# A change to a kernel

A Trainium2 kernel in raw Bass. Each change is traced through the code before it is run; then its result is given, and at the end why.

## The inputs

From the reference program:

~~~python
kernel_name = 'mk_xattn_ffn_d4_seqx_r4_3cb82f'
~~~

The reference program's inputs, by name, type and shape:

~~~text
x: float32 [8, 256, 256]
ctx_1024: float32 [8, 256, 256]
mask_BxSxS2_ik1: int32 [8, 256, 256]
L0_xattn_Wq: float32 [256, 256]
L0_xattn_bq: float32 [256]
L0_xattn_Wk: float32 [256, 256]
L0_xattn_bk: float32 [256]
L0_xattn_Wv: float32 [256, 256]
L0_xattn_bv: float32 [256]
L0_xattn_Wo: float32 [256, 256]
L0_xattn_bo: float32 [256]
L0_ffn_W1: float32 [1024, 256]
L0_ffn_b1: float32 [1024]
L0_ffn_W2: float32 [256, 1024]
L0_ffn_b2: float32 [256]
L1_xattn_ln_g: float32 [256]
L1_xattn_ln_b: float32 [256]
L1_xattn_Wq: float32 [256, 1024]
L1_xattn_Wkv: float32 [256, 2048]
L1_xattn_Wm: float32 [256, 1024]
L1_xattn_Wo: float32 [1024, 256]
L1_xattn_bo: float32 [256]
L1_ffn_gate_w1: float32 [256, 256]
L1_ffn_gate_b1: float32 [256]
L1_ffn_gate_w2: float32 [8, 256]
L1_ffn_gate_b2: float32 [8]
L1_ffn_W1: float32 [1024, 256]
L1_ffn_b1: float32 [1024]
L1_ffn_W2: float32 [256, 1024]
L1_ffn_b2: float32 [256]
L1_ffn_TW1: float32 [8, 1024, 256]
L1_ffn_Tb1: float32 [8, 1024]
L1_ffn_TW2: float32 [8, 256, 1024]
L1_ffn_Tb2: float32 [8, 256]
L2_xattn_Wq: float32 [256, 256]
L2_xattn_bq: float32 [256]
L2_xattn_Wk: float32 [256, 256]
L2_xattn_bk: float32 [256]
L2_xattn_Wv: float32 [256, 256]
L2_xattn_bv: float32 [256]
L2_xattn_Wg: float32 [256, 256]
L2_xattn_bg: float32 [256]
L2_xattn_Wo: float32 [256, 256]
L2_xattn_bo: float32 [256]
L2_ffn_sg: float32 [704, 256]
L2_ffn_su: float32 [704, 256]
L2_ffn_sd: float32 [256, 704]
L2_ffn_rg: float32 [7, 704, 256]
L2_ffn_ru: float32 [7, 704, 256]
L2_ffn_rd: float32 [7, 256, 704]
L2_ffn_wr: float32 [7, 256]
L2_ffn_rb: float32 [7]
L3_xattn_w_cq: float32 [256]
L3_xattn_b_cq: float32 []
L3_xattn_w_c: float32 [256]
L3_xattn_b_c: float32 []
L3_xattn_w_q: float32 [256]
L3_xattn_b_q: float32 []
L3_xattn_W_l: float32 [256, 1024]
L3_xattn_b_l: float32 [256]
L3_ffn_norm_weight: float32 [256]
L3_ffn_gate_w: float32 [8, 256]
L3_ffn_w1: float32 [8, 512, 256]
L3_ffn_b1: float32 [8, 512]
L3_ffn_w2: float32 [8, 256, 512]
L3_ffn_b2: float32 [8, 256]
~~~

## The kernel

This version passes the check below. Parts that the changes do not touch are left out, as marked.

~~~python
from contextlib import ExitStack
import concourse.bass as bass
from concourse import mybir
F32 = mybir.dt.float32
F32R = mybir.dt.float32r
BF16 = mybir.dt.bfloat16
I32 = mybir.dt.int32
U32 = mybir.dt.uint32
ALU = mybir.AluOpType
ACT = mybir.ActivationFunctionType
AX = mybir.AxisListType
P = 128
B, S, D = 8, 256, 256
TOK = B * S
NT = TOK // P
TPB = S // P
GROUP = NT // 2
KD = D // P
# ... lines 19 to 27 left out
NE = 8
# ... lines 29 to 42 left out
def semaphores(nc, ctx, stage, names):
    names = names.split()
    free = sorted(nc.free_semaphores)
    first = next(n for n in free if all(n + i in free for i in range(len(names))))
    sems = [nc.alloc_semaphore(f"{stage}_{n}", first + i) for i, n in enumerate(names)]
    def end():
        nc.all_engine_barrier(sems_to_clear=range(first, first + len(sems)))
        for s in sems:
            nc.release_semaphore(s)
    ctx.callback(end)
    return sems
def x_tile(sh, t):
    return sh.X[:, bass.ds(t * D, D)]
def x_batch(sh, b):
    return sh.X[:, bass.ds(b * TPB * D, TPB * D)]
def tiles(ap, n=TPB):
    return ap.rearrange("p (t d) -> p t d", t=n)
def over_tiles(ap, n=TPB):
    return ap.unsqueeze(1).to_broadcast([P, n, ap.shape[1]])
def layernorm_vector(dve, sh, src, dst, stats, stats_ready, rstd_ready, normed, b, eps=LN_EPS, per=1, k=0, n=TPB):
    layernorm_statistics(dve, sh, src, stats, stats_ready, b, eps, per, k, n)
    layernorm_apply(dve, sh, src, dst, rstd_ready, normed, b, per, k, n)
def layernorm_statistics(dve, sh, src, stats, stats_ready, b, eps=LN_EPS, per=1, k=0, n=TPB):
    for t in range(n):
        ins = dve.bn_stats(sh.bn6[:, t, :], src(t))
    ins.then_inc(stats, 1)
    dve.wait_ge(stats, b * (3 * per) + 3 * k + 1)
    dve.sem_inc(stats, 1)
    for t in range(n):
        ins = dve.bn_aggr(sh.mv[:, t, :], sh.bn6[:, t, :])
# ... lines 73 to 75 left out
def layernorm_apply(dve, sh, src, dst, rstd_ready, normed, b, per=1, k=0, n=TPB):
    dve.wait_ge(rstd_ready, b * per + k + 1)
    for t in range(n):
        ins = dve.tensor_scalar(dst[:, t, :], src(t), sh.mv[:, t, 0:1], sh.rstd[:, t:t + 1], ALU.subtract, ALU.mult)
    ins.then_inc(normed, 1)
def layernorm_pool(pool, sh, stats_ready, rstd_ready, k, n=TPB):
    pool.wait_ge(stats_ready, k + 1)
    pool.tensor_tensor(sh.rstd[:, 0:n], sh.var[:, 0:n], sh.minus_half[:, 0:n], ALU.pow).then_inc(rstd_ready, 1)
def transpose_batch(pe, sh, out, src, n_rows=TPB, n_cols=KD):
# ... lines 85 to 88 left out
def product(pe, out, lhsT, rhs):
    n = len(lhsT)
    for k in range(n):
        ins = pe.matmul(out, lhsT[k], rhs[k], start=(k == 0), stop=(k == n - 1))
    return ins
# ... lines 94 to 98 left out
        ins = pe.matmul(out, lhsT[k][1], rhs[k][0], start=False, stop=(k == n - 1))
    return ins
def stage_start(nc, sh, d):
    with ExitStack() as ctx:
        zeroed, made = semaphores(nc, ctx, "st", "zeroed made")
        block = ctx.enter_context(nc.Block())
        @block.gpsimd
        def _(pool):
            pool.memset(sh.ident[:], 0.0).then_inc(zeroed, 1)
            pool.wait_ge(zeroed, 1)
            pool.affine_select(out=sh.ident[:], in_=sh.ident[:], compare_op=ALU.not_equal, fill=1.0, base=0,
# ... lines 110 to 114 left out
            pool.tensor_copy(sh.ident16[:], sh.ident[:]).then_inc(made, 1)
            pool.wait_ge(made, 5)
def layer0_ffn(nc, sh, ctx):
    def sb(name, shape, dt=F32):
        return ctx.enter_context(nc.sbuf_tensor("b_" + name, shape, dt))
    ff = Shared()
    ff.w, ff.wq = sb("w", [P, 2, KD * F0]), sb("wq", [P, 2, KD * F0], BF16)
# ... lines 122 to 134 stand in the diff
        sp.dma_start(dst, d[name]).then_inc(ff.w_loaded, 16)
def ffn_sum_weights(dve, ff, k):
    dve.wait_ge(ff.w_loaded, 4 * 16)
# ... lines 138 to 141 left out
def ffn_scale_weights(dve, sh, ff):
    dve.wait_ge(ff.total_ps, 1)
    dve.tensor_scalar(ff.wscale[:], sh.bank[0][:, 0:2], 1.0 / (D * F0), QEPS, ALU.mult, ALU.max).then_inc(ff.chain, 1)
    dve.wait_ge(ff.chain, 2)
    dve.reciprocal(ff.winv[:], ff.wscale[:]).then_inc(ff.chain, 1)
    dve.wait_ge(ff.chain, 3)
    for k in range(2):
        dve.tensor_scalar(ff.w[:, k], ff.w[:, k], ff.winv[:, k:k + 1], ROUND, ALU.mult, ALU.add).then_inc(ff.chain, 1)
def ffn_ternary(dve, ff, k, bounded, ready):
    dve.wait_ge(ff.chain, 5)
    dve.tensor_scalar(ff.w[:, k], ff.w[:, k], ROUND, 1.0, ALU.subtract, ALU.min).then_inc(bounded, 1)
    dve.wait_ge(bounded, 1)
    dve.tensor_scalar(ff.wq[:, k], ff.w[:, k], -1.0, None, ALU.max).then_inc(ready, 1)
def ffn_quantize(dve, wscale, b, x, absmax, inv, scale, k, rounded, steps, ready):
    dve.tensor_reduce(absmax[:], x[:], AX.X, ALU.max, apply_absolute_value=True).then_inc(steps, 1)
    dve.wait_ge(steps, b * 4 + 1)
    dve.tensor_scalar(absmax[:], absmax[:], QEPS, None, ALU.max).then_inc(steps, 1)
    dve.wait_ge(steps, b * 4 + 2)
    dve.tensor_scalar(scale[:], absmax[:], wscale[:, k:k + 1], 1.0 / QB, ALU.mult, ALU.mult)
    dve.reciprocal(inv[:], absmax[:]).then_inc(steps, 1)
    dve.wait_ge(steps, b * 4 + 3)
    dve.tensor_scalar(inv[:], inv[:], QB, None, ALU.mult).then_inc(steps, 1)
    dve.wait_ge(steps, b * 4 + 4)
    for t in range(TPB):
        dve.tensor_scalar(rounded[:, t], x[:, t], inv[:, t:t + 1], ROUND, ALU.mult, ALU.add).then_inc(ready, 1)
def ffn_statistics(dve, sh, ff, b):
    layernorm_statistics(dve, sh, lambda t: x_tile(sh, b * TPB + t), ff.stats, ff.stats_ready, b)
# ... lines 169 to 175 stand in the diff
    pool.tensor_scalar(rounded[:, t], rounded[:, t], ROUND + QB, ROUND - QB - 1.0, ALU.min, ALU.max).then_inc(ready, 1)
def ffn_take_in(pool, sh, ff, b):
    layernorm_pool(pool, sh, ff.stats_ready, ff.rstd_ready, b)
    for t in range(TPB):
        ffn_clamp(pool, ff, b, ff.xr, t, ff.xr_rounded, ff.xr_ready)
def ffn_integers(act, ff, b, rounded, q, rounded_ready, ready):
    for t in range(TPB):
        act.wait_ge(rounded_ready, b * TPB + t + 1)
        act.activation(q[:, t], rounded[:, t], ACT.Identity, bias=ff.unround[:, 0:1]).then_inc(ready, 1)
def stage_l0(nc, sh, d):
    with ExitStack() as ctx:
        ff = layer0_ffn(nc, sh, ctx)
        l0_attention(nc, sh, d, ff)
        l0_ffn(nc, sh, d, ff)
def l0_attention(nc, sh, d, ff):
    with ExitStack() as ctx:
        def sb(name, shape, dt=F32):
            return ctx.enter_context(nc.sbuf_tensor("a_" + name, shape, dt))
# ... lines 194 to 202 left out
        mask, lowered = sb("mask", [P, TPB, S], I32), sb("lowered", [P, 2, TPB * S])
        xn, xnT = sb("xn", [P, TPB, D]), sb("xnT", [P, 2, KD, S], F32R)
# ... lines 205 to 211 left out
        (kq_loaded, wv_loaded, wo_loaded, w_high, w_ready, bias_ready, v_cleared, first_x_loaded, x_loaded, ctx_loaded, mask_loaded, lowered_ready,
         ctx_high, ctx_ready, stats, stats_ready, rstd_ready, xn_ready, job_ps, job_high, q_bias_ready, job_ready, v_high, v_ready,
         s_ps, s_read, max_ready, exp_ready, rsums_ready, probs_ready, probsT_ps, probsT_high, probsT_ready, values_ps, att_ready,
         bo_added, x_done) = semaphores(
# ... lines 216 to 219 left out
        bank, psum = sh.bank, sh.psum
# ... lines 221 to 226 left out
        SLOTS = {0: ("turn", 0), 1: ("out", 0), 2: ("v", 0), 3: ("kq", 0), 4: ("kq", 1), 6: ("kq", 2), 7: ("kq", 3)}
# ... lines 228 to 493 left out
        def _(pe):
# ... lines 495 to 539 left out
            def turn(U):
# ... lines 541 to 569 left out
            for U in range(UNITS + 1):
                if U < UNITS:
                    turn(U)
# ... lines 573 to 582 left out
def l0_ffn(nc, sh, d, ff):
    with ExitStack() as ctx:
        def sb(name, shape, dt=F32):
            return ctx.enter_context(nc.sbuf_tensor("b_" + name, shape, dt))
        KF = F0 // P
        wq, wscale, b1, b2 = ff.wq, ff.wscale, ff.b1, ff.b2
# ... lines 589 to 680 stand in the diff
                    for c in range(KD):
                        at = (t * KD + c) * P
# ... lines 683 to 695 stand in the diff
                        ins = pe.transpose(hqT_p[t][:].bitcast(BF16)[:, c * P:(c + 1) * P], hq[:, t, c * P:(c + 1) * P], sh.ident16[:])
                    ins.then_inc(ff.hqT_ps, 1)
                pe.wait_ge(ff.out_read, b)
                for t in range(TPB):
                    pe.wait_ge(ff.hqT_ready, b * TPB + t + 1)
# ... lines 701 to 716 stand in the diff
            return ctx.enter_context(nc.sbuf_tensor("c_" + name, shape, dt))
        SK = 2 * S
        KC = SK // P
        HR = H // 2
        MR = HR * DH1 // P
# ... lines 722 to 726 left out
        w_stage = sb("w_stage", [P, 2, 4, KD, P])
        w_split = sb("w_split", [P, 2, 4, KD, MR * P], F32R)
# ... lines 729 to 731 left out
        x1, xn = sb("x1", [P, TPB, D]), sb("xn", [P, TPB, D])
# ... lines 733 to 739 left out
        w_loaded = semaphores(nc, ctx, "c", "w_loaded0 w_loaded1")
        (s_loaded, w_high, w_ready, ctx_loaded, ctx_high, ctx_ready, x_high, x_ready, stats, stats_ready,
         rstd_ready, xn_ready, xnT_ready, job_ps, job_high, job_ready, mem_ready, first_turned, s_ps, max_ready, exp_ready, rsums_ready, probs_ready,
         probsT_ps, probsT_high, probsT_ready, values_ps, other_ready, att_ready, x_done) = semaphores(
            nc, ctx, "c", "s_loaded w_high w_ready ctx_loaded ctx_high ctx_ready x_high x_ready stats stats_ready "
            "rstd_ready xn_ready xnT_ready job_ps job_high job_ready mem_ready first_turned s_ps max_ready exp_ready rsums_ready probs_ready "
            "probsT_ps probsT_high probsT_ready values_ps other_ready att_ready x_done")
        bank, psum = sh.bank, sh.psum
# ... lines 748 to 751 left out
        SLOTS = {(0, 1): ("v", 2), (1, 0): ("v", 3), (1, 1): ("kx", 0), (2, 1): ("q", 0), (3, 0): ("km", 0), (3, 1): ("out", 0),
# ... lines 753 to 756 left out
        def plan(kind, n, r, where, slot=None):
# ... lines 758 to 869 left out
        def _(dve):
# ... lines 871 to 886 left out
            def add_out(n):
                _, t, r, where, _, _ = jobs[n]
                b, half = r % B, r // B
                ps = bank[where][:, 0:D]
                if turn_of(n) is not None:
                    dve.wait_ge(xnT_ready, KD * turn_of(n) + t + 1)
                if r < 0:
                    dve.wait_ge(job_ready, n)
                    dve.sem_inc(job_ready, 1)
                    return
                dve.wait_ge(job_ps, n + 1)
                xt = x_tile(sh, b * TPB + t)
                if half == 0:
                    dve.tensor_tensor(xt, xt, ps, ALU.add).then_inc(job_ready, 1)
                    dve.wait_ge(job_ready, n + 1)
                    dve.tensor_tensor(xt, xt, bo[:], ALU.add).then_inc(x_done, 1)
                else:
                    dve.wait_ge(x_done, b * TPB + t + 1)
                    dve.tensor_tensor(xt, xt, ps, ALU.add).then_inc(job_ready, 1)
# ... lines 906 to 1079 left out
        def _(pe):
# ... lines 1081 to 1144 left out
            def turn(U):
# ... lines 1146 to 1189 left out
def stage_l1_ffn(nc, sh, d):
    with ExitStack() as ctx:
        def sb(name, shape, dt=F32):
            return ctx.enter_context(nc.sbuf_tensor("d_" + name, shape, dt))
# ... lines 1194 to 1209 left out
        xn = m1[:, 0, 0:2].rearrange("p a (b d) -> p (a b) d", d=D)
# ... lines 1211 to 1222 left out
        bank = sh.bank
# ... lines 1224 to 1382 left out
def stage_l2_attention(nc, sh, d):
    with ExitStack() as ctx:
        def sb(name, shape, dt=F32):
            return ctx.enter_context(nc.sbuf_tensor("e_" + name, shape, dt))
# ... lines 1387 to 1389 left out
        xn = sb("xn", [P, 2 * TPB, D])
        v, probs, xo = [sb(n, [P, 2, TPB, D]) for n in ("v", "probs", "xo")]
        ctxT, xnT, qT, kT, gate, probsT, att = [sb(n, [P, 2, KD, S]) for n in ("ctxT", "xnT", "qT", "kT", "gate", "probsT", "att")]
        negmax, sums, rsums = sb("negmax", [P, 2, TPB]), sb("sums", [P, 2, TPB]), sb("rsums", [P, 2, TPB])
        w_loaded, bias_ready, stats, stats_ready, rstd_ready, xn_ready = semaphores(
# ... lines 1395 to 1402 left out
        g_p, s_p, probsT_p, att_p, out_p = xnT_p, k_p, v_p, q_p, xnT_p
# ... lines 1404 to 1502 left out
        def _(pe):
# ... lines 1504 to 1521 left out
            def do_pair(i, last):
# ... lines 1523 to 1550 left out
                for a in range(2):
# ... lines 1552 to 1555 left out
                    ins.then_inc(out_ps[a], 1)
# ... lines 1557 to 1563 left out
def experts(nc, sh, d, tag, layer, width, gated):
    with ExitStack() as ctx:
        def sb(name, shape, dt=F32):
            return ctx.enter_context(nc.sbuf_tensor(f"{tag}_{name}", shape, dt))
        NR = E2 if gated else E3
        OWN, LAST = (7, 9) if gated else (0, 0)
        TILES = (2 * TOK + NR * (P - 1)) // P
        ALL = OWN + TILES + LAST
        SLOTS = 2 if gated else 4
        SEQ = NR + (2 if gated else 0)
        XB, YB = 4, 4
        NC = -(-width // P)
        NIN = 2 if gated else 1
        WIN, WCOLS = NIN * KD * width, NIN * KD * width + NC * D
        PER = NIN * width
        HW = NC * P
        w_stage = sb("w_stage", [P, WCOLS])
        w_split = sb("w_split", [P, SLOTS, 2, WCOLS], F32R)
        wr, small = sb("wr", [P, KD, NE]), sb("small", [P, NE])
        if not gated:
            nw, b2, wtsT = sb("nw", [P, KD]), sb("b2", [NE, D]), sb("wtsT", [NE, TOK])
            ms, rms = sb("ms", [P, GROUP]), sb("rms", [P, GROUP])
            b1, b1_rows = sb("b1", [P, NE, NC]), sb("b1_rows", [P, NE, NC * P])
            square = b1_rows[:, 0:NE // 2].rearrange("p e (t d) -> p (e t) d", d=D)
            wt1, wt2, wts = sb("wt1", [P, NT, NE]), sb("wt2", [P, NT, NE]), sb("wts", [P, NT, NE])
        iota_i, iota, iota_t = sb("iota_i", [P, TILES], I32), sb("iota", [P, NE]), sb("iota_t", [P, TILES])
        tri, same, mask = sb("tri", [P, P]), sb("same", [P, NE]), sb("mask", [P, P + NE])
        upto = sb("upto", [P, NE, NE])
        xn = sb("xn", [P, NT, D])
        xnT = sb("xnT", [P, 2, KD, TOK], F32R)
        wr_split = sb("wr_split", [P, KD, 2, NE], F32R)
        logits, top, topi, topf = sb("logits", [P, NT, NE]), sb("top", [P, NT, 8]), sb("topi", [P, NT, 8], U32), sb("topf", [P, NT, 8])
        dl, rw1, rw2 = sb("dl", [P, NT]), sb("rw1", [P, NT]), sb("rw2", [P, NT])
# ... lines 1597 to 1602 stand in the diff
        xs, xT = sb("xs", [P, XB, D]), sb("xT", [P, 2, 2, D], F32R)
        act_out, h = sb("act_out", [P, 2, 832 if gated else HW]), sb("h", [P, 2, HW])
        hT = sb("hT", [P, 2, 2, HW], F32R)
        y = sb("y", [P, YB, D])
        spare = w_stage[:, 0:NT * D] if gated else b1_rows[:].rearrange("p e w -> p (e w)")
# ... lines 1608 to 1619 stand in the diff
        scattered, gathered = sh.scattered[layer], sh.gathered[layer]
        bank = sh.bank
        turned_p, y_p = bank[5], [bank[6], bank[7]]
        route_p = bank[5]
        SMALL = [(wr, layer + "_wr"), (small, layer + "_small")] + ([] if gated else [(nw, layer + "_nw"), (b2, layer + "_b2")])
        n_small = len(SMALL) + (0 if gated else 1)
        N_IN = 3 if gated else 1
        COMBINE_AT = {ALL - 4: 0, ALL - 3: 1, ALL - 2: 2}
        HT_PARTS = 2 if gated else 1
        def routed(n):
            return OWN <= n < OWN + TILES
        def own_tile(n):
            return n if n < OWN else n - TILES
# ... lines 1633 to 1636 left out
        def _(sp):
            def load_weights(s):
                if s:
                    sp.wait_ge(w_ready, s)
                at = (s - 1) % NE if gated else s
                sp.dma_start(w_stage[:], d[layer + "_w"][:, at, 0:WCOLS]).then_inc(w_loaded, 16)
            for dst, name in SMALL:
                sp.dma_start(dst[:], d[name]).then_inc(s_loaded, 16)
            if not gated:
                sp.dma_start(b1[:], d[layer + "_w"][:, :, WCOLS:WCOLS + NC]).then_inc(s_loaded, 16)
# ... lines 1647 to 1651 left out
            for s in range(2, SEQ):
                load_weights(s)
        @block.gpsimd
        def _(pool):
# ... lines 1656 to 1658 left out
            for g in range(NT // GROUP):
                layernorm_pool(pool, sh, stats_ready, rstd_ready, g, n=GROUP)
                if not gated:
                    pool.wait_ge(ms_ready, g + 1)
# ... lines 1663 to 1678 stand in the diff
                split(1)
            pool.wait_ge(sh.zeroed, 16)
            pool.wait_ge(route_ready, 1)
            for t in range(NT):
                for k in range(2):
                    pool.indirect_dma_start(out=sh.x_sorted[:, :], out_offset=bass.IndirectOffsetOnAxis(ap=dest[:, k, t:t + 1], axis=0),
                                            in_=xn[:, t], in_offset=None).then_inc(scattered, 16)
            pool.wait_ge(table_ready, 1)
            for s in range(1 if gated else 2, SEQ):
                split(s)
            pool.wait_ge(w_ready, SEQ)
            for i in range(YB):
                pool.wait_ge(y_stored[i], 16 * len(range(i, TILES, YB)))
            for t in range(NT):
                for k, into in enumerate((xn, y_second)):
# ... lines 1694 to 1697 left out
        def _(dve):
            def statistics(g):
                layernorm_statistics(dve, sh, lambda t: x_tile(sh, g * GROUP + t), stats, stats_ready, g, n=GROUP)
# ... lines 1701 to 1705 left out
            def normalize():
                statistics(0)
                for g in range(NT // GROUP):
# ... lines 1709 to 1723 left out
                    if g == 0:
                        dve.wait_ge(s_loaded, 16 * n_small)
                        dve.tensor_copy(wr_split[:, :, 0], wr[:]).then_inc(wr_high, 1)
                        dve.wait_ge(wr_high, 1)
                        dve.tensor_tensor(wr_split[:, :, 1], wr[:], wr_split[:, :, 0].bitcast(F32), ALU.subtract).then_inc(wr_ready, 1)
# ... lines 1729 to 1748 left out
            def choose():
# ... lines 1750 to 1759 left out
                dve.tensor_tensor(dl[:], top[:, :, 1], top[:, :, 0], ALU.subtract).then_inc(top_ready, 1)
# ... lines 1761 to 1772 left out
            def route():
# ... lines 1774 to 1778 left out
                link(dve.tensor_scalar(n_tiles[:], n_tiles[:], ROUND, 1.0, ALU.subtract, ALU.max))
                link(dve.tensor_tensor(before[:], upto[:], n_tiles[:].unsqueeze(1).to_broadcast([P, NE, NE]), ALU.mult))
                link(dve.tensor_reduce(ends_f[:], before[:], AX.X, ALU.add))
                link(dve.tensor_tensor(starts[:], ends_f[:], n_tiles[:], ALU.subtract))
                link(dve.scalar_tensor_tensor(pos[:], starts[:].unsqueeze(1).to_broadcast([P, NT, NE]), float(P), rank, ALU.mult, ALU.add))
                dve.tensor_tensor(picked[:, 0], first[:], pos[:], ALU.mult)
                link(dve.tensor_tensor(picked[:, 1], second[:], pos[:], ALU.mult))
# ... lines 1786 to 1791 stand in the diff
                dve.tensor_copy(tile_e[:], tile_e_f[:]).then_inc(table_ready, 1)
            def biases():
                dve.tensor_tensor(wt1[:], first[:], over_e(rw1[:].unsqueeze(2)), ALU.mult)
                link(dve.tensor_tensor(wt2[:], second[:], over_e(rw2[:].unsqueeze(2)), ALU.mult))
                dve.tensor_tensor(wts[:], wt1[:], wt2[:], ALU.add).then_inc(wts_ready, 1)
                for n in range(NT // 4):
                    dve.wait_ge(wtsT_ps, n + 1)
                    dve.tensor_copy(wtsT[:, n * 512:(n + 1) * 512], bank[n % 2][0:NE, :]).then_inc(wtsT_ready, 1)
                for n in range(NT // 2):
                    dve.wait_ge(bias_ps, n + 1)
                    dve.tensor_tensor(sh.X[:, n * 512:(n + 1) * 512], sh.X[:, n * 512:(n + 1) * 512], bank[2 + n % 4][:], ALU.add)\
                       .then_inc(bias_read, 1)
            def low_xT(n):
                r = n - OWN
                dve.wait_ge(xT_high, r + 1)
                if gated:
                    dve.tensor_tensor(xT[:, r % 2, 1], turned_p[:, 0:D], xT[:, r % 2, 0].bitcast(F32), ALU.subtract).then_inc(xT_ready, 1)
                else:
                    for c in range(KD):
                        ins = dve.scalar_tensor_tensor(xT[:, r % 2, 1, c * P:(c + 1) * P], turned_p[:, c * P:(c + 1) * P], nw[:, c:c + 1],
                                                       xT[:, r % 2, 0, c * P:(c + 1) * P].bitcast(F32), ALU.mult, ALU.subtract)
                    ins.then_inc(xT_ready, 1)
            def gate(n):
                k = n % 2
                dve.wait_ge(in_ps, n * N_IN + 2)
# ... lines 1817 to 1823 left out
            def add_b1(n):
                k = n % 2
                dve.wait_ge(in_ps, n + 1)
                e = dve.value_load(tile_e[0:1, n:n + 1], min_val=0, max_val=NR - 1)
                dve.tensor_tensor(act_out[:, k], bank[k][:], b1_rows[:, bass.ds(e, 1), :].rearrange("p e w -> p (e w)"), ALU.add)\
                   .then_inc(act_ready, 1)
            def low_hT(n):
# ... lines 1831 to 1833 left out
                dve.tensor_tensor(hT[:, k, 1, 0:512], ps[0][:], hT[:, k, 0, 0:512].bitcast(F32), ALU.subtract).then_inc(hT_ready, 1)
# ... lines 1835 to 1839 left out
            def take_y(n):
                dve.wait_ge(down_ps, n + 1)
                if not routed(n):
                    xt = x_tile(sh, own_tile(n))
                    dve.tensor_tensor(xt, y_p[n % 2][:, 0:D], xt, ALU.add).then_inc(y_ready, 1)
# ... lines 1845 to 1888 left out
        def _(act):
            def high_xT(n):
# ... lines 1891 to 1894 left out
                else:
                    for c in range(KD):
                        ins = act.activation(xT[:, r % 2, 0, c * P:(c + 1) * P], turned_p[:, c * P:(c + 1) * P], ACT.Copy,
                                             scale=nw[:, c:c + 1])
# ... lines 1899 to 1911 left out
            def high_hT(n):
                k = n % 2
                for i, ps in enumerate(hT_p(n)):
                    act.wait_ge(hT_ps, n * HT_PARTS + i + 1)
                    w = 256 if i else 512
                    act.activation(hT[:, k, 0, i * 512:i * 512 + w], ps[:, 0:w], ACT.Copy).then_inc(hT_high, 1)
            def keep_y(n):
# ... lines 1919 to 1921 left out
                act.activation(y[:, n % YB], y_p[n % 2][:, 0:D], ACT.Copy).then_inc(y_ready, 1)
# ... lines 1923 to 1927 left out
            for g in range(NT // GROUP):
# ... lines 1929 to 1933 left out
                for c in range(KD):
                    for n in range(2):
                        act.wait_ge(xnT_ps, (g * KD + c) * 2 + n + 1)
                        at = (g * 2 + n) * 512
                        act.activation(xnT[:, 0, c, at:at + 512], bank[2 * c + n][:], ACT.Copy,
                                       scale=1.0 if gated else nw[:, c:c + 1]).then_inc(xnT_high, 1)
            act.wait_ge(top_ready, 1)
            act.activation(rw2[:], dl[:], ACT.Exp).then_inc(exp_ready, 1)
            for n in range(-3, ALL):
                if routed(n + 3):
# ... lines 1944 to 1948 left out
                if routed(n - 1):
# ... lines 1950 to 1955 left out
        def _(pe):
            def turn_x(n):
                r = n - OWN
# ... lines 1959 to 1961 left out
                else:
                    pe.wait_ge(table_ready, 1)
# ... lines 1964 to 1970 stand in the diff
                w = w_split[:, bass.ds(slot[n], 1), hl, cols].rearrange("p o c -> p (o c)") if routed(n) else w_split[:, 0, hl, cols]
                return w.rearrange("p (j m c) -> p j m c", m=2, c=P)[:, :, part] if gated and part < 2 else w
            def w_out(n, c, hl):
                cols = slice(WIN + c * D, WIN + (c + 1) * D)
                return w_split[:, bass.ds(slot[n], 1), hl, cols].rearrange("p o c -> p (o c)") if routed(n) else w_split[:, 0, hl, cols]
# ... lines 1976 to 1990 stand in the diff
                    if gated:
                        if n and part != 1:
# ... lines 1993 to 1998 left out
                    product_split(pe, out, x, [[w_in(n, c, hl, part) for hl in range(2)] for c in range(KD)]).then_inc(in_ps, 1)
            def turn_h(n):
# ... lines 2001 to 2004 left out
                for i, ps in enumerate(hT_p(n)):
                    for c in range(4 * i, min(NC, 4 * i + 4)):
                        ins = pe.transpose(ps[:, (c - 4 * i) * P:(c - 4 * i + 1) * P], h[:, n % 2, c * P:(c + 1) * P], sh.ident[:])
# ... lines 2008 to 2013 stand in the diff
                for c in range(NC):
                    high = hT[:, n % 2, 0, c * P:(c + 1) * P]
# ... lines 2016 to 2042 left out
            pe.wait_ge(wr_ready, 1)
# ... lines 2044 to 2052 left out
            else:
                ranks()
                for e in range(NE):
                    if e >= 4:
                        pe.wait_ge(b1_ready, e - 3)
                    for c in range(NC):
                        ins = pe.transpose(bank[e % 4][:, c * P:(c + 1) * P], b1[:, e, c:c + 1].to_broadcast([P, P]), sh.ident[:])
                    ins.then_inc(b1_ps, 1)
                pe.wait_ge(b1_ready, NE)
                pe.wait_ge(wts_ready, 1)
                for n in range(NT // 4):
                    if n >= 2:
                        pe.wait_ge(wtsT_ready, n - 1)
# ... lines 2066 to 2087 left out
def layer3_routing(nc, sh, ctx):
    def sb(name, shape, dt=F32):
        return ctx.enter_context(nc.sbuf_tensor("h_" + name, shape, dt))
    ro = Shared()
    ro.w_stage, ro.w_split = sb("w_stage", [P, W3]), sb("w_split", [P, SLOTS3, 2, W3], F32R)
# ... lines 2093 to 2097 left out
    ro.xt, ro.xtT = sb("xt", [P, 2, PAIR, D]), sb("xtT", [P, KD, PAIR * P])
# ... lines 2099 to 2135 left out
        ins = dve.bn_stats(ro.bn6[:, t, :], x_tile(sh, i * PAIR + t))
# ... lines 2137 to 2139 left out
        ins = dve.bn_aggr(ro.mv[:, t, :], ro.bn6[:, t, :])
# ... lines 2141 to 2154 left out
        ins = dve.tensor_scalar(ro.xt[:, i % 2, t], x_tile(sh, i * PAIR + t), ro.mv[:, t, 0:1], ro.rstd[:, PAIR + t:PAIR + t + 1],
                                ALU.subtract, ALU.mult)
# ... lines 2157 to 2175 left out
        ins = act.activation(x, x, ACT.Identity, bias=ro.shift[:, t:t + 1], scale=ro.grow[:, t:t + 1])
# ... lines 2177 to 2180 left out
        ins = product(pe, out[:, t * NE:(t + 1) * NE], [ro.xtT[:, c, t * P:(t + 1) * P] for c in range(KD)],
                      [ro.wr[:, c] for c in range(KD)])
# ... lines 2183 to 2187 left out
        ins = dve.max(ro.top[:, i * PAIR + t], out[:, t * NE:(t + 1) * NE])
    step(ins)
    for t in range(PAIR):
        ins = dve.max_index(ro.topi[:, i * PAIR + t], ro.top[:, i * PAIR + t], out[:, t * NE:(t + 1) * NE])
# ... lines 2192 to 2225 left out
def l3_attention(nc, sh, d, ro, steps):
    with ExitStack() as ctx:
        def sb(name, shape, dt=F32):
            return ctx.enter_context(nc.sbuf_tensor("g_" + name, shape, dt))
# ... lines 2230 to 2232 left out
        xn = sb("xn", [P, 2 * TPB, D])
        cx, probs, xo = [sb(n, [P, 2, TPB, D]) for n in ("cx", "probs", "xo")]
# ... lines 2235 to 2237 left out
        w_loaded, bias_ready, stats, stats_ready, rstd_ready, xn_ready = semaphores(
# ... lines 2239 to 2247 left out
        out_p = [(s_p[a][:, 0:D], probsT_p[a][:, 0:D]) for a in range(2)]
# ... lines 2249 to 2466 left out
def l3_experts(nc, sh, d, ro, steps):
    with ExitStack() as ctx:
        def sb(name, shape, dt=F32):
            return ctx.enter_context(nc.sbuf_tensor("h_" + name, shape, dt))
        TILES = TILES3
        NC, WIN = F3 // P, KD * F3
        LAST = B // 2 - 1
        dl, rw1, rw2 = sb("dl", [P, NT]), sb("rw1", [P, NT]), sb("rw2", [P, NT])
        totals, pos = sb("totals", [P, P]), sb("pos", [P, NT, NE])
        n_tiles, before, ends, ends_f = sb("n_tiles", [P, NE]), sb("before", [P, NE, NE]), sb("ends", [P, NE], I32), sb("ends_f", [P, NE])
        starts, picked = sb("starts", [P, NE]), sb("picked", [P, 2, NT, NE])
        passed, tile_e_f, tile_e = sb("passed", [P, TILES, E3 - 1]), sb("tile_e_f", [P, TILES]), sb("tile_e", [P, TILES], I32)
# ... lines 2479 to 2490 left out
        bank = sh.bank
# ... lines 2492 to 2494 left out
        slot = {}
# ... lines 2496 to 2532 left out
        def _(dve):
# ... lines 2534 to 2591 left out
            def add_b1(n):
                dve.wait_ge(ro.in_ps, n + 1)
                slot[n] = dve.value_load(tile_e[0:1, n:n + 1], min_val=0, max_val=E3 - 1)
                dve.tensor_tensor(act_out[:, n % 2], in_p[n % 2][:], ro.b1_rows[:, bass.ds(slot[n], 1), :].rearrange("p e w -> p (e w)"),
                                  ALU.add).then_inc(ro.act_ready, 1)
# ... lines 2597 to 2658 left out
        def _(pe):
# ... lines 2660 to 2685 left out
            expert = {}
# ... lines 2687 to 2724 left out
def program(nc, d, out, n_stages=99):
    with ExitStack() as ctx:
        def sb(name, shape, dt=F32):
            return ctx.enter_context(nc.sbuf_tensor(name, shape, dt))
        sh = Shared()
        sh.X = sb("X", [P, NT * D])
        sh.ident, sh.ident16 = sb("ident", [P, P]), sb("ident16", [P, P], BF16)
        sh.ones, sh.minus_half = sb("ones", [P, P]), sb("minus_half", [P, GROUP])
        sh.bn6, sh.mv = sb("bn6", [P, GROUP, 6]), sb("mv", [P, GROUP, 2])
        sh.var, sh.rstd = sb("var", [P, GROUP]), sb("rstd", [P, GROUP])
        sh.psum = ctx.enter_context(nc.psum_tensor("bank", [P, 8, 512], F32))
        sh.bank = [sh.psum[:, i] for i in range(8)]
        sh.zero = sb("zero", [P, D])
        sh.zeroed = ctx.enter_context(nc.semaphore("zeroed"))
        sh.scattered = {n: ctx.enter_context(nc.semaphore(f"{n}_scattered")) for n in ("L2", "L3")}
        sh.gathered = {n: [ctx.enter_context(nc.semaphore(f"{n}_gathered{q}")) for q in range(k)] for n, k in (("L2", GQ), ("L3", 8))}
        sh.x_sorted = nc.dram_tensor("x_sorted", (TILES2 * P, D), F32).ap()
        sh.y_sorted = nc.dram_tensor("y_sorted", (TILES2 * P, D), F32).ap()
        sh.x_rows = nc.dram_tensor("x_rows", (TOK, D), F32).ap()
        sh.y_rows = nc.dram_tensor("y_rows", (2 * TOK + TILES3 * P, D), F32).ap()
        sh.b1_rows = nc.dram_tensor("b1_rows", (E3, F3), F32).ap()
        sh.out = out
# ... lines 2747 to 2749 left out
def laid_out(inputs):
# ... lines 2751 to 2806 left out
    def expert(w_in, w_out, tail=()):
# ... lines 2808 to 2835 left out
~~~

## The check

Each version is built for the chip and then run in the instruction-level simulator with its race detector on. The run must end, and the outputs must be finite and agree with the reference within bounds. A version can fail by a data race, a semaphore race, a deadlock, NaN or inf, wrong values, a read of memory that it has not written, or a refusal by the build. The simulator fills memory that was never written with NaN and refuses most reads of bytes that still belong to an earlier tile.

## Change 1, to the kernel above

~~~diff
--- before.py
+++ after.py
@@ -122,13 +122,14 @@
     ff.wsum, ff.wscale, ff.winv = sb("wsum", [P, 2]), sb("wscale", [P, 2]), sb("winv", [P, 2])
     ff.b1, ff.b2, ff.unround = sb("b1", [P, F0]), sb("b2", [P, D]), sb("unround", [P, 1])
     ff.xn, ff.xr, ff.xq, ff.xqT = sb("xn", [P, TPB, D]), sb("xr", [P, TPB, D]), sb("xq", [P, TPB, D], BF16), sb("xqT", [P, TPB, D], BF16)
-    ff.xa, ff.xinv, ff.xscale = sb("xa", [P, TPB]), sb("xinv", [P, TPB]), sb("xscale", [P, TPB])
+    ff.xa, ff.xinv, ff.xscale, ff.back = sb("xa", [P, TPB]), sb("xinv", [P, TPB]), sb("xscale", [P, 2, TPB]), sb("back", [P, TPB])
     (ff.w_loaded, ff.chain, ff.sum_ready, ff.total_ps, ff.w1_bounded, ff.w1_ready, ff.w2_bounded, ff.w2_ready, ff.stats, ff.stats_ready, ff.rstd_ready, ff.xn_ready, ff.x_chain,
-     ff.xr_ready, ff.xq_ready, ff.xqT_ps, ff.xqT_ready, ff.h_ps, ff.h_scaled, ff.gelu_done, ff.h_chain, ff.hr_ready, ff.hq_ready,
-     ff.hqT_ps, ff.hqT_ready, ff.out_ps, ff.out_read, ff.x_done, ff.xr_rounded, ff.hr_rounded, ff.turn) = semaphores(
+     ff.xr_ready, ff.xq_ready, ff.xqT_ps, ff.xqT_ready, ff.h_ps, ff.gelu_done, ff.h_chain, ff.hr_ready, ff.hq_ready,
+     ff.hqT_ps, ff.hqT_ready, ff.out_ps, ff.out_read, ff.x_done, ff.xr_rounded, ff.hr_rounded, ff.turn,
+     ff.back_ready, ff.diag_ready, ff.added) = semaphores(
         nc, ctx, "b", "w_loaded chain sum_ready total_ps w1_bounded w1_ready w2_bounded w2_ready stats stats_ready rstd_ready xn_ready x_chain "
-        "xr_ready xq_ready xqT_ps xqT_ready h_ps h_scaled gelu_done h_chain hr_ready hq_ready hqT_ps hqT_ready out_ps "
-        "out_read x_done xr_rounded hr_rounded turn")
+        "xr_ready xq_ready xqT_ps xqT_ready h_ps gelu_done h_chain hr_ready hq_ready hqT_ps hqT_ready out_ps "
+        "out_read x_done xr_rounded hr_rounded turn back_ready diag_ready added")
     return ff
 def ffn_load_weights(sp, ff, d):
     for dst, name in [(ff.w[:, 0], "L0_w1"), (ff.w[:, 1], "L0_w2"), (ff.b1[:], "L0_b1"), (ff.b2[:], "L0_b2")]:
@@ -169,7 +170,9 @@
 def ffn_quantize_x(dve, sh, ff, b):
     layernorm_apply(dve, sh, lambda t: x_tile(sh, b * TPB + t), ff.xn, ff.rstd_ready, ff.xn_ready, b)
     dve.wait_ge(ff.xn_ready, b + 1)
-    ffn_quantize(dve, ff.wscale, b, ff.xn, ff.xa, ff.xinv, ff.xscale, 0, ff.xr, ff.x_chain, ff.xr_rounded)
+    ffn_quantize(dve, ff.wscale, b, ff.xn, ff.xa, ff.xinv, ff.xscale[:, b % 2], 0, ff.xr, ff.x_chain, ff.xr_rounded)
+    dve.wait_ge(ff.diag_ready, TPB * b)
+    dve.tensor_scalar(ff.back[:], ff.xinv[:], ff.winv[:, 0:1], None, ALU.mult).then_inc(ff.back_ready, 1)
 def ffn_clamp(pool, ff, b, rounded, t, rounded_ready, ready):
     pool.wait_ge(rounded_ready, b * TPB + t + 1)
     pool.sem_inc(ff.turn, 1)
@@ -589,92 +592,93 @@
         xr, xq, xqT, xscale = ff.xr, ff.xq, ff.xqT, ff.xscale
         h, hr, hq = sb("h", [P, TPB, F0]), sb("hr", [P, TPB, F0]), sb("hq", [P, TPB, F0], BF16)
         hqT = sb("hqT", [P, TPB, F0], BF16)
-        ha, hinv, hscale = sb("ha", [P, TPB]), sb("hinv", [P, TPB]), sb("hscale", [P, TPB])
-        xo = sb("xo", [P, TPB, D])
+        ha, hinv, hscale = sb("ha", [P, TPB]), sb("hinv", [P, TPB]), sb("hscale", [P, 2, TPB])
+        diag = sb("diag", [P, TPB, P])
         bank = sh.bank
-        xqT_p, h_p = bank[0], [[bank[1], bank[2]], [bank[3], bank[4]]]
+        xqT_p, h_p = bank[0], [sh.psum[:, 1:3], sh.psum[:, 3:5]]
         hqT_p, out_p = [bank[5], bank[6]], bank[7]
         w1q = wq[:, 0].rearrange("p (c f) -> p c f", c=KD)
         w2q = wq[:, 1].rearrange("p (c f) -> p c f", c=KF)
         block = ctx.enter_context(nc.Block())
         @block.gpsimd
         def _(pool):
-            def batch(b, ahead):
+            def add_bias(b):
+                pool.tensor_tensor(tiles(x_batch(sh, b)), tiles(x_batch(sh, b)), over_tiles(b2[:]), ALU.add).then_inc(ff.x_done, 1)
+            add_bias(0)
+            ffn_take_in(pool, sh, ff, 1)
+            add_bias(1)
+            for b in range(B):
                 for t in range(TPB):
                     ffn_clamp(pool, ff, b, hr, t, ff.hr_rounded, ff.hr_ready)
-                if ahead >= 2:
+                if b + 2 < B:
                     ffn_take_in(pool, sh, ff, b + 2)
-                pool.wait_ge(ff.out_read, b + 1)
-                pool.sem_inc(ff.turn, 1)
-                pool.tensor_tensor(x_batch(sh, b), x_batch(sh, b), xo[:].rearrange("p t d -> p (t d)"), ALU.add).then_inc(ff.x_done, 1)
-            ffn_take_in(pool, sh, ff, 1)
-            with pool.Fori(0, B - 2) as b:
-                batch(b, ahead=2)
-            batch(B - 2, ahead=1)
-            batch(B - 1, ahead=0)
+                    add_bias(b + 2)
         @block.vector
         def _(dve):
-            def keep_xqT(b):
-                dve.wait_ge(ff.xqT_ps, b + 1)
-                dve.tensor_copy(xqT[:].rearrange("p t d -> p (t d)"), xqT_p[:].bitcast(BF16)[:, 0:TPB * D]).then_inc(ff.xqT_ready, 1)
-            def scale_hidden(b):
-                for t in range(TPB):
-                    dve.wait_ge(ff.h_ps, b * TPB + t + 1)
-                    for n in range(2):
-                        ins = dve.scalar_tensor_tensor(h[:, t, n * 512:(n + 1) * 512], h_p[t][n][:], xscale[:, t:t + 1],
-                                                       b1[:, n * 512:(n + 1) * 512], ALU.mult, ALU.add)
-                    ins.then_inc(ff.h_scaled, 1)
-            def batch(b, ahead):
-                dve.wait_ge(ff.gelu_done, b * TPB + TPB)
-                ffn_quantize(dve, wscale, b, h, ha, hinv, hscale, 1, hr, ff.h_chain, ff.hr_rounded)
-                if ahead >= 1:
-                    dve.wait_ge(ff.hr_rounded, b * TPB + TPB)
-                    scale_hidden(b + 1)
-                if ahead >= 2:
-                    ffn_statistics(dve, sh, ff, b + 2)
-                    ffn_quantize_x(dve, sh, ff, b + 2)
+            def add_out(b):
                 dve.wait_ge(ff.out_ps, b + 1)
                 dve.wait_ge(ff.x_done, b + 1)
                 for t in range(TPB):
-                    ins = dve.scalar_tensor_tensor(xo[:, t], out_p[:, t * D:(t + 1) * D], hscale[:, t:t + 1], b2[:], ALU.mult, ALU.add)
+                    xt = x_tile(sh, b * TPB + t)
+                    ins = dve.scalar_tensor_tensor(xt, out_p[:, t * D:(t + 1) * D], hscale[:, b % 2, t:t + 1], xt, ALU.mult, ALU.add)
                 ins.then_inc(ff.out_read, 1)
-                if ahead >= 2:
-                    keep_xqT(b + 2)
-            dve.sem_inc(ff.x_done, 1)
-            keep_xqT(0)
             ffn_ternary(dve, ff, 1, ff.w2_bounded, ff.w2_ready)
-            scale_hidden(0)
             ffn_statistics(dve, sh, ff, 1)
             ffn_quantize_x(dve, sh, ff, 1)
-            keep_xqT(1)
-            with dve.Fori(0, B - 2) as b:
-                batch(b, ahead=2)
-            batch(B - 2, ahead=1)
-            batch(B - 1, ahead=0)
-            dve.wait_ge(ff.x_done, B + 1)
+            for b in range(B):
+                dve.wait_ge(ff.gelu_done, b * TPB + TPB)
+                ffn_quantize(dve, wscale, b, h, ha, hinv, hscale[:, b % 2], 1, hr, ff.h_chain, ff.hr_rounded)
+                if b + 2 < B:
+                    ffn_statistics(dve, sh, ff, b + 2)
+                if b:
+                    add_out(b - 1)
+                if b + 2 < B:
+                    ffn_quantize_x(dve, sh, ff, b + 2)
+            add_out(B - 1)
+            dve.wait_ge(ff.out_read, B)
         @block.scalar
         def _(act):
+            def lay_diagonal(b):
+                act.wait_ge(ff.back_ready, b + 1)
+                act.wait_ge(ff.h_ps, b * TPB)
+                for t in range(TPB):
+                    act.activation(diag[:, t], sh.ident[:], ACT.Copy, scale=ff.back[:, t:t + 1]).then_inc(ff.diag_ready, 1)
+            def keep_xqT(b):
+                act.wait_ge(ff.xqT_ps, b + 1)
+                act.activation(xqT[:].rearrange("p t d -> p (t d)"), xqT_p[:].bitcast(BF16)[:, 0:TPB * D], ACT.Copy).then_inc(ff.xqT_ready, 1)
             def gelu(b):
                 for t in range(TPB):
-                    act.wait_ge(ff.h_scaled, b * TPB + t + 1)
-                    act.activation(h[:, t], h[:, t], ACT.Gelu).then_inc(ff.gelu_done, 1)
-            def batch(b, ahead):
+                    act.wait_ge(ff.h_ps, b * TPB + t + 1)
+                    if b:
+                        act.wait_ge(ff.hr_rounded, (b - 1) * TPB + t + 1)
+                    act.activation(h[:, t], h_p[t].rearrange("p a f -> p (a f)"), ACT.Gelu, scale=xscale[:, b % 2, t:t + 1])\
+                       .then_inc(ff.gelu_done, 1)
+            lay_diagonal(0)
+            keep_xqT(0)
+            gelu(0)
+            lay_diagonal(1)
+            ffn_integers(act, ff, 1, xr, xq, ff.xr_ready, ff.xq_ready)
+            keep_xqT(1)
+            for b in range(B):
                 ffn_integers(act, ff, b, hr, hq, ff.hr_ready, ff.hq_ready)
+                if b + 1 < B:
+                    gelu(b + 1)
                 for t in range(TPB):
                     act.wait_ge(ff.hqT_ps, b * TPB + t + 1)
                     act.activation(hqT[:, t], hqT_p[t][:].bitcast(BF16), ACT.Copy).then_inc(ff.hqT_ready, 1)
-                if ahead >= 1:
-                    gelu(b + 1)
-                if ahead >= 2:
+                if b + 2 < B:
+                    lay_diagonal(b + 2)
                     ffn_integers(act, ff, b + 2, xr, xq, ff.xr_ready, ff.xq_ready)
-            gelu(0)
-            ffn_integers(act, ff, 1, xr, xq, ff.xr_ready, ff.xq_ready)
-            with act.Fori(0, B - 2) as b:
-                batch(b, ahead=2)
-            batch(B - 2, ahead=1)
-            batch(B - 1, ahead=0)
+                    keep_xqT(b + 2)
         @block.tensor
         def _(pe):
+            def add_b1(b):
+                for t in range(TPB):
+                    pe.wait_ge(ff.diag_ready, b * TPB + t + 1)
+                    if b:
+                        pe.wait_ge(ff.gelu_done, (b - 1) * TPB + t + 1)
+                    for n in range(2):
+                        pe.matmul(h_p[t][:, n], diag[:, t], b1[:, n * 512:(n + 1) * 512], start=True, stop=False)
             def take_in(b):
                 pe.wait_ge(ff.xq_ready, b * TPB + TPB)
                 for t in range(TPB):
@@ -683,13 +687,18 @@
                         ins = pe.transpose(xqT_p[:].bitcast(BF16)[:, at:at + P], xq[:, t, c * P:(c + 1) * P], sh.ident16[:])
                 ins.then_inc(ff.xqT_ps, 1)
                 pe.wait_ge(ff.xqT_ready, b + 1)
-                pe.wait_ge(ff.h_scaled, b * TPB)
                 for t in range(TPB):
                     for n in range(2):
-                        ins = product(pe, h_p[t][n][:], [xqT[:, t, c * P:(c + 1) * P] for c in range(KD)],
-                                      [w1q[:, c, n * 512:(n + 1) * 512] for c in range(KD)])
+                        for c in range(KD):
+                            ins = pe.matmul(h_p[t][:, n], xqT[:, t, c * P:(c + 1) * P], w1q[:, c, n * 512:(n + 1) * 512],
+                                            start=False, stop=(c == KD - 1))
                     ins.then_inc(ff.h_ps, 1)
-            def batch(b, ahead):
+            pe.wait_ge(ff.w1_ready, 1)
+            for b in range(2):
+                add_b1(b)
+                take_in(b)
+            pe.wait_ge(ff.w2_ready, 1)
+            for b in range(B):
                 for t in range(TPB):
                     pe.wait_ge(ff.hq_ready, b * TPB + t + 1)
                     for c in range(KF):
@@ -701,16 +710,9 @@
                     ins = product(pe, out_p[:, t * D:(t + 1) * D], [hqT[:, t, c * P:(c + 1) * P] for c in range(KF)],
                                   [w2q[:, c] for c in range(KF)])
                 ins.then_inc(ff.out_ps, 1)
-                if ahead >= 2:
+                if b + 2 < B:
+                    add_b1(b + 2)
                     take_in(b + 2)
-            pe.wait_ge(ff.w1_ready, 1)
-            take_in(0)
-            take_in(1)
-            pe.wait_ge(ff.w2_ready, 1)
-            with pe.Fori(0, B - 2) as b:
-                batch(b, ahead=2)
-            batch(B - 2, ahead=1)
-            batch(B - 1, ahead=0)
 def stage_l1_attention(nc, sh, d):
     with ExitStack() as ctx:
         def sb(name, shape, dt=F32):
@@ -1597,6 +1599,7 @@
         first, second, chosen = sb("first", [P, NT, NE]), sb("second", [P, NT, NE]), sb("chosen", [P, NT, NE])
         totals, pos = sb("totals", [P, P]), sb("pos", [P, NT, NE])
         n_tiles, before, ends, ends_f = sb("n_tiles", [P, NE]), sb("before", [P, NE, NE]), sb("ends", [P, NE], I32), sb("ends_f", [P, NE])
+        in_ends = sb("in_ends", [P, NE], I32)
         starts, picked = sb("starts", [P, NE]), sb("picked", [P, 2, NT, NE])
         passed, tile_e_f, tile_e = sb("passed", [P, TILES, NR - 1]), sb("tile_e_f", [P, TILES]), sb("tile_e", [P, TILES], I32)
         dest_f, dest = sb("dest_f", [P, 2, NT]), sb("dest", [P, 2, NT], I32)
@@ -1608,12 +1611,12 @@
         y_second = spare.rearrange("p (t d) -> p t d", d=D)
         (s_loaded, stats, stats_ready, rstd_ready, xn_ready, ms_ready, rms_ready, t_ready, xnT_ps, xnT_high, xnT_kept, logits_ps,
          iota_ready, tri_ready, step, top_ready, exp_ready, chosen_ready, totals_ps, totals_ready, rank_ps, table_ready, route_ready,
-         wts_ready, wtsT_ps, wtsT_ready, bias_ps, bias_read, b1_ps, b1_ready, w_loaded, w_taken, w_high, w_ready, wr_high, wr_ready,
+         wts_ready, wtsT_ps, wtsT_ready, bias_ps, bias_read, b1_ps, b1_ready, w_loaded, w_taken, w_high, w_in_ready, w_ready, wr_high, wr_ready,
          turned_ps, xT_high, xT_ready, in_ps, act_ready, h_ready, hT_ps, hT_high, hT_ready, down_ps, y_ready, summed,
          *slots) = semaphores(
             nc, ctx, tag, "s_loaded stats stats_ready rstd_ready xn_ready ms_ready rms_ready t_ready xnT_ps xnT_high xnT_kept "
             "logits_ps iota_ready tri_ready step top_ready exp_ready chosen_ready totals_ps totals_ready rank_ps table_ready "
-            "route_ready wts_ready wtsT_ps wtsT_ready bias_ps bias_read b1_ps b1_ready w_loaded w_taken w_high w_ready wr_high wr_ready "
+            "route_ready wts_ready wtsT_ps wtsT_ready bias_ps bias_read b1_ps b1_ready w_loaded w_taken w_high w_in_ready w_ready wr_high wr_ready "
             "turned_ps xT_high xT_ready in_ps act_ready h_ready hT_ps hT_high hT_ready down_ps y_ready summed "
             + " ".join([f"xs_loaded{i}" for i in range(XB)] + [f"y_stored{i}" for i in range(YB)]))
         xs_loaded, y_stored = slots[:XB], slots[XB:]
@@ -1663,16 +1666,25 @@
                     pool.tensor_tensor(rms[:], ms[:], sh.minus_half[:], ALU.pow).then_inc(rms_ready, 1)
             def split(s):
                 pool.wait_ge(w_loaded, 16 * s + 16)
-                if gated and s == SLOTS:
+                k, e = s % SLOTS, s - SLOTS - 1
+                if s == SLOTS:
+                    pool.wait_ge(in_ps, N_IN * OWN)
+                elif s > SLOTS:
+                    pool.wait_ge(in_ps, pool.value_load(in_ends[0:1, e:e + 1], min_val=N_IN * (OWN + 1), max_val=N_IN * (OWN + TILES)))
+                pool.sem_inc(w_taken, 1)
+                pool.tensor_copy(w_split[:, k, 0, 0:WIN], w_stage[:, 0:WIN]).then_inc(w_high, 1)
+                pool.wait_ge(w_high, 2 * s + 1)
+                pool.tensor_tensor(w_split[:, k, 1, 0:WIN], w_stage[:, 0:WIN], w_split[:, k, 0, 0:WIN].bitcast(F32), ALU.subtract)\
+                    .then_inc(w_in_ready, 1)
+                if s == SLOTS:
                     pool.wait_ge(down_ps, OWN)
-                elif s >= SLOTS:
-                    e = s - SLOTS - (1 if gated else 0)
+                elif s > SLOTS:
                     pool.wait_ge(down_ps, pool.value_load(ends[0:1, e:e + 1], min_val=OWN + 1, max_val=OWN + TILES))
                 pool.sem_inc(w_taken, 1)
-                k = s % SLOTS
-                pool.tensor_copy(w_split[:, k, 0], w_stage[:]).then_inc(w_high, 1)
-                pool.wait_ge(w_high, s + 1)
-                pool.tensor_tensor(w_split[:, k, 1], w_stage[:], w_split[:, k, 0].bitcast(F32), ALU.subtract).then_inc(w_ready, 1)
+                pool.tensor_copy(w_split[:, k, 0, WIN:WCOLS], w_stage[:, WIN:WCOLS]).then_inc(w_high, 1)
+                pool.wait_ge(w_high, 2 * s + 2)
+                pool.tensor_tensor(w_split[:, k, 1, WIN:WCOLS], w_stage[:, WIN:WCOLS], w_split[:, k, 0, WIN:WCOLS].bitcast(F32),
+                                   ALU.subtract).then_inc(w_ready, 1)
             pool.wait_ge(xn_ready, NT // GROUP)
             split(0)
             if not gated:
@@ -1786,6 +1798,7 @@
                 link(dve.tensor_reduce(dest_f[:], picked[:], AX.X, ALU.add))
                 dve.tensor_copy(dest[:], dest_f[:]).then_inc(route_ready, 1)
                 dve.tensor_scalar(ends[:], ends_f[:], float(OWN), None, ALU.add)
+                dve.tensor_scalar(in_ends[:], ends_f[:], float(N_IN), float(N_IN * OWN), ALU.mult, ALU.add)
                 link(dve.tensor_tensor(passed[:], iota_t[:].unsqueeze(2).to_broadcast([P, TILES, NR - 1]),
                                        ends_f[:, 0:NR - 1].unsqueeze(1).to_broadcast([P, TILES, NR - 1]), ALU.is_ge))
                 link(dve.tensor_reduce(tile_e_f[:], passed[:], AX.X, ALU.add))
@@ -1964,7 +1977,7 @@
                 for c in range(KD):
                     ins = pe.transpose(turned_p[:, c * P:(c + 1) * P], xs[:, r % XB, c * P:(c + 1) * P], sh.ident[:])
                 ins.then_inc(turned_ps, 1)
-            slot = {}
+            slot, expert = {}, {}
             def w_in(n, k, hl, part):
                 at = k * PER
                 cols = slice(at, at + 512) if not gated else slice(at, at + 1024) if part < 2 else slice(at + 1024, at + PER)
@@ -1976,15 +1989,15 @@
             def project_in(n):
                 if routed(n):
                     r = n - OWN
-                    e = pe.value_load(tile_e[0:1, r:r + 1], min_val=0, max_val=NR - 1)
+                    e = expert[n] = pe.value_load(tile_e[0:1, r:r + 1], min_val=0, max_val=NR - 1)
                     s = e + (1 if gated else 0)
                     slot[n] = s % SLOTS
-                    pe.wait_ge(w_ready, s + 1)
+                    pe.wait_ge(w_in_ready, s + 1)
                     pe.wait_ge(xT_ready, r + 1)
                     x = [[xT[:, r % 2, hl, c * P:(c + 1) * P] for hl in range(2)] for c in range(KD)]
                 else:
                     if n in (0, OWN + TILES):
-                        pe.wait_ge(w_ready, 1 if n == 0 else SEQ)
+                        pe.wait_ge(w_in_ready, 1 if n == 0 else SEQ)
                     t = own_tile(n)
                     x = [[xnT[:, hl, c, t * P:(t + 1) * P] for hl in range(2)] for c in range(KD)]
                 for part in range(N_IN):
@@ -2008,6 +2021,10 @@
                     ins.then_inc(hT_ps, 1)
             def project_out(n):
                 pe.wait_ge(hT_ready, HT_PARTS * (n + 1))
+                if routed(n):
+                    pe.wait_ge(w_ready, expert[n] + 2)
+                elif n in (0, OWN + TILES):
+                    pe.wait_ge(w_ready, 1 if n == 0 else SEQ)
                 if n >= 2:
                     pe.wait_ge(y_ready, n - 1)
                 out = y_p[n % 2][:, 0:D]
~~~

### Trace

1. Inventory, in diff order.
- `layer0_ffn`: `xscale` becomes [P,2,TPB]; `back` is new; semaphore `h_scaled` goes; `back_ready`, `diag_ready`, `added` come.
- `ffn_quantize_x`: scale slot `b % 2`, a wait on `diag_ready`, a write of `back`.
- `l0_ffn` buffers: `hscale` in two slots, `diag` replaces `xo`, `h_p` is banks 1-2 and 3-4.
- `l0_ffn` Pool: adds `b2` to X early. DVE: `scale_hidden` and `keep_xqT` leave, `add_out` is delayed. ACT: gains the diagonal, `keep_xqT`, and Gelu from PSUM. PE: gains `add_b1`. Loops are unrolled.
- `experts`: `in_ends`, `w_in_ready`, a two-part `split`, and `expert[n]` with waits in `project_out`.

2. Name counts. The tuple has 13 + 9 + 8 + 3 = 33 names and the string lists the same 33 in order. `added` is never used. `diag` takes 2*128*4 = 1024 bytes where `xo` took 2048, so space falls in `l0_ffn`.

3. Is the bias arithmetic right? `xinv` ends as QB/absmax, `winv` is 1/wscale, and `xscale` is absmax*wscale/QB. So `back` = 1/xscale. The matmul gives `diag.T @ b1` = back[m]*b1[m,n] with `start=True`, and the two bf16 products add with `start=False`. Gelu's `scale` multiplies by xscale and yields xscale*product + b1. Each matmul fills one 512-column bank. By the Trainium skill's PSUM page, the first matmul clears that bank's bits and later ones accumulate; each bank has one group open. The values are right.

4. Does early `b2` spoil the layernorm? `add_bias(1)` follows `ffn_take_in(1)`, whose clamps wait `xr_rounded` 3 and 4, after DVE's `layernorm_apply(1)`. `add_bias(b + 2)` has the same place. Batch 0 is normalised in `l0_attention`, before that stage's closing barrier; its exact call is left out. `add_out(b)` waits `x_done` b+1. X is ordered.

5. PSUM and diagonal reuse.
- `add_b1(2)` waits `gelu_done` 3 then 4, so Gelu(1) has read each bank pair.
- `lay_diagonal(2)` waits `h_ps` 4, so take_in(1)'s matmuls, and the earlier reads of `diag`, are over.
- `back` for batch 2 waits `diag_ready` 4.
- `xscale` slot 0 is rewritten for batch 2 after `gelu_done` 2.
- `hscale` slot 0 at b=2 follows `add_out(0)` at b=1 on the same engine, and DVE's wait on its own `h_chain` 10 before the write covers that read.
These hold.

6. The other batch buffers. Gelu(b) writes `h[:, t]` after `hr_rounded` (b-1)*2+t+1. DVE writes `hr(b)` after `gelu_done` 2b+2; Gelu(b) stands behind ACT's integers of `hr(b-1)`, so that read is closed too. `hq(b)` follows ACT's wait on `hqT_ps` of b-1. `xq(b+2)` follows `keep_xqT(b+1)`, which waited for the transposes.

7. What orders `xr`? DVE writes it at `dve.tensor_scalar(rounded[:, t], ...)`, Pool clamps it, and ACT reads it in `ffn_integers(act, ff, 1, xr, xq, ...)`. The question is whether DVE's write for batch 2 follows ACT's read for batch 1.
The old DVE ran `scale_hidden(b + 1)` before `ffn_quantize_x(b + 2)`. At b=0 that waited `h_ps` 3 and 4, which need take_in(1), hence `xq_ready` 4, hence ACT's read. That block is removed.

8. New DVE at b=0, wait by wait:
- `gelu_done` 2. On ACT, gelu(0) precedes `lay_diagonal(1)` and the `xr` integers of batch 1, so this does not cover the read.
- `h_chain` 1 to 4, DVE's own.
- `stats` waits, own. `if b:` skips `add_out`.
- `rstd_ready` 3, from Pool. Pool before it waited `xr_rounded` 4, `hr_rounded` 1 and 2, and `stats_ready` 3, all DVE's counts. None comes from ACT.
- `xn_ready` 3 and `x_chain` 9 to 12, own.
Then `xr` is written. The one further ACT count, `diag_ready` TPB*2 = 4, comes after `ffn_quantize` has returned. Even then it only shows `lay_diagonal(1)`, which ACT issues before those integers. Nothing orders ACT's read of xr(1) with DVE's write of xr(2).

9. A middle trip, b=3. DVE waits `gelu_done` 8 (Gelu of batch 3) and `out_ps` 3 in `add_out(2)`. ACT reads xr(4) at the end of its iteration 2, after gelu(3) and after the hqT copies of batch 2. `out_ps` 3 needs nothing that ACT issues after those copies. `rstd_ready` 6 comes from Pool without any ACT wait. The write of xr(5) is unordered again. The last trip with an intake, b=5 writing xr(7) over xr(6), is the same. ACT will often be early, since DVE has a whole hidden quantisation first, but elapsed time supplies no semaphore edge.

10. Waiting cycles in this stage? PE at iteration b needs `out_read` b, from `add_out(b-1)`, which needs `out_ps` b from the previous PE iteration. `keep_xqT(b+2)` needs take_in(b+2), which needs the diagonal laid just before on ACT. No cycle.

11. `experts`, gated: SLOTS 2, N_IN 3, OWN 7. split(2) waits `in_ps` 21, all three parts of seven own tiles. split(3) takes e=0: slot 1 held s=1, expert 0, and `in_ends` = 3*ends_f+21 matches its last tile. `in_ends` is written before `table_ready`, which Pool waits for. `project_out` waits expert+2 = s+1. SP reloads `w_stage` at `w_ready` s, after the second part. The previous occupant's outputs finish at earlier tiles, since every expert has at least one tile. It closes. Ungated, expert+2 would exceed s+1 by one; the stage list is left out, and `l3_experts` appears to serve layer 3.

12. Weighing. Arithmetic, PSUM reuse and the expert split hold. The fault is the lost ordering on `ff.xr`, first met when DVE rounds batch 2 while ACT's integer pass over batch 1 is not known to be finished. A detector that goes by ordering should report it whatever the timing. The forecast is a data race on `xr`.

Verdict before the run: it fails with a data race (chance of passing: 13 in 100).

### Result

The version failed with a data race.

~~~text
RaceCondition: Single-core race (core 0)
WRITE(b_xr) without proper synchronization with prior op READ(b_xr) which is Activation instruction #406, but this WRITE is only synchronized with Activation instructions through #403.
Prior Instruction I-5576 : ACT Activation wait:S[b_xr_ready]>=3 out=[dt.bfloat16@b_xq_set:[[512, 128], [1, 256]]] in=[dt.float32@b_xr_set:[[512, 128], [1, 256]], dt.float32@b_unround_set:[[1, 128], [1, 1]], 1, 0] func=ActivationFunctionType.Identity  update:S[b_xq_ready]++1
Current Instruction I-5313 : DVE TensorScalarPtr wait:S[b_x_chain]>=12 out=[dt.float32@b_xr_set:[[512, 128], [1, 256]]] in=[dt.float32@b_xn_set:[[512, 128], [1, 256]], dt.float32@b_xinv_set:[[2, 128], [1, 1]], 12582912] op0=AluOpType.mult reverse0=False op1=AluOpType.add reverse1=False apply_transpose=False is_tensor_scalar_addr=False is_scalar_tensor_tensor=False is_tensor_tensor_scan=False negate_second_output=False  update:S[b_xr_rounded]++1
~~~

## Trying a fix

Step 8 found it: the WRITE is DVE's rounding of batch 2 (`b_x_chain` 12), and the READ, Activation #406 after `b_xr_ready` 3, is the first integer pass of batch 1. DVE's knowledge of ACT ends at #403. Only `xq_ready` 4 closes both tiles' reads.

~~~diff
--- before.py
+++ after.py
@@ -171,4 +171,5 @@
     layernorm_apply(dve, sh, lambda t: x_tile(sh, b * TPB + t), ff.xn, ff.rstd_ready, ff.xn_ready, b)
     dve.wait_ge(ff.xn_ready, b + 1)
+    dve.wait_ge(ff.xq_ready, TPB * b)
     ffn_quantize(dve, ff.wscale, b, ff.xn, ff.xa, ff.xinv, ff.xscale[:, b % 2], 0, ff.xr, ff.x_chain, ff.xr_rounded)
     dve.wait_ge(ff.diag_ready, TPB * b)
~~~

`xq_ready` reaches TPB * b only after both reads of `xr` for batch b - 1, so every rewrite is covered, b=5 writing `xr(7)` included. For b=1 the count needs the batch 0 integers, likely in `l0_attention`. ACT reaches each awaited pass in `l0_ffn` using `back_ready` and `h_ps` of earlier batches, so no cycle appears. The remaining risk is a second fault hidden by this one, perhaps in the split weights of `experts`. Chance of passing: 86 in 100.

The patched version passed the check.

The run confirms that the race on `xr` is gone and shows no second fault; the patched version was not run on a chip. The patch cures the fault. "Only `xq_ready` 4 closes both tiles' reads" is too strong: a DVE wait on `xqT_ps` 2 or `h_ps` 4 implies it. The absolute maximum and its reciprocal, which do not touch `xr`, now wait too; the order is needed only before the rounding loop. The try's cycle argument names only some of ACT's waits: each awaited pass from batch 1 on also stands behind `xqT_ps` and `xr_ready`, and the later ones behind `hr_ready`, `hr_rounded` and `hqT_ps`. The run ended without a deadlock.

## Why change 1 failed

The Trainium skill's architecture page gives the rule: engines are independent, and unsynchronised access to the same memory is a real hazard. Besides the block that step 7 names, DVE's own `keep_xqT(1)` protected these lines before the change, because its transposes needed the integers of batch 1. The change moved that wait to ACT. A chip could overwrite rows before ACT reads them, likely only when ACT lags (not run).

The trace in hindsight. The forecast of the trace was right. Step 8 decided it by listing DVE's waits before the batch 2 write and finding `gelu_done` 2 as the last ACT count. Step 7 named a true protection, though not the only one.

The recounts of 33 names, `x_chain` 9 to 12, `diag_ready` 4, `in_ps` 21, and `expert+2` = s+1 when gated hold.

Step 4 on batch 0's normalisation and step 11 on the ungated case rested on left-out lines. The patched version passed with every other hunk of the change in place, so the simulator also accepted the PSUM accumulation, the early `b2`, the wait graph and the expert split together; no run tested one of them alone.

To carry over. When work moves from one engine to another, list the semaphore waits that leave with it. Check that every earlier read of each buffer or slot that the old engine still rewrites is ordered before the rewrite, by a direct wait or through a chain of waits.
